# A change to a kernel

A Trainium2 kernel in Tile for eight cores. Each change is traced through the code before it is run; then its result is given, and at the end why.

## The inputs

From the reference program:

~~~python
kernel_name = 'mk_metaformer_d2_conv_nchw128_67af74'
~~~

The reference program's inputs, by name, type and shape, before any split over the cores:

~~~text
x: bfloat16 [4, 128, 128, 128]
L0_conv_w_off: bfloat16 [18, 128, 3, 3]
L0_conv_w_conv: bfloat16 [128, 128, 3, 3]
L0_ffn_router_w: bfloat16 [128, 8]
L0_ffn_router_b: bfloat16 [8]
L0_ffn_expert_w: bfloat16 [8, 128, 128]
L0_ffn_expert_b: bfloat16 [8, 128]
L1_conv_alphas: bfloat16 [128, 128]
L1_conv_betas: bfloat16 [128, 128]
L1_ffn_gate_w: bfloat16 [64, 128]
L1_ffn_gate_b: bfloat16 [64]
L1_ffn_weight1: bfloat16 [64, 129, 512]
L1_ffn_weight2: bfloat16 [64, 513, 128]
~~~

## The kernel

This version passes the check below. Parts that the changes do not touch are left out, as marked.

~~~python
import heapq
from contextlib import ExitStack
import concourse.bass as bass
import concourse.tile as tile
from concourse import mybir
from concourse.libnrt import ArmIdentity, get_dma_mask_from_physical
F32 = mybir.dt.float32
F16 = mybir.dt.float16
BF16 = mybir.dt.bfloat16
ALU = mybir.AluOpType
ACT = mybir.ActivationFunctionType
AX = mybir.AxisListType
I32 = mybir.dt.int32
U32 = mybir.dt.uint32
_STAGE = 4
_FAR = -16.0
NB = 9
NJ = 11
GW = 132
XW = 136
def input_shard_spec():
    ex = ("core_a", "core_b", "hbm")
    return {"L1_ffn_weight1": (ex, None, None), "L1_ffn_weight2": (ex, None, None)}
def kernel(tc, ins, outs):
    nc = tc.nc
    es = ExitStack()
    with es:
        _body(tc, nc, ins, outs, es)
def _affine_eq(nc, t, base, pattern, cm, fill):
    nc.gpsimd.affine_select(out=t, in_=t, compare_op=ALU.not_equal, fill=fill,
                            base=base, pattern=pattern, channel_multiplier=cm)
def _body(tc, nc, ins, outs, es):
    out = outs[0]
    x = ins["x"]
    pid = nc.partition_id()
    half = nc.snap(pid % 2) if hasattr(nc, "snap") else pid % 2
    img = nc.snap(pid // 2) if hasattr(nc, "snap") else pid // 2
    const = es.enter_context(tc.tile_pool(name="const", bufs=1))
    big = es.enter_context(tc.tile_pool(name="big", bufs=1))
    PSUM = bass.MemoryType.PSUM
    nc.scalar.preload_act_table_set("natural_log_exp_and_others")
    x1 = big.tile([128, 65 * 128], F16, name="x1", tag="A")
    ident = const.tile([128, 128], F16, name="ident")
    cmat = const.tile([128, 128], F16, name="cmat")
    ones = const.tile([128, 1], BF16, name="ones")
    epsc = const.tile([128, 2], F32, name="epsc")
    CE = const.tile([128, 8, 128], F16, name="CE")
    CR = const.tile([128, 8], F16, name="CR")
    rb8 = const.tile([128, 8], F32, name="rb8")
    EB = const.tile([128, 128], F16, name="EB")
    CA = const.tile([128, 128], F16, name="CA")
    GC = const.tile([128, 64], F16, name="GC")
    R = const.tile([128, 128], F16, name="R")
    wgt8 = const.tile([128, 8], F32, name="wgt8")
    identb = const.tile([128, 128], BF16, name="identb")
    gate_groups = [range(0, 4), range(4, 8), range(8, 12), range(12, 17)]
    rows_of = [(4 * c, 4) for c in range(16)] + [(64, 1)]
    dr = es.enter_context(tc.tile_pool(name="dr", bufs=1, space=bass.MemoryType.DRAM))
    gds = [dr.tile([n, 2, 8, 128], F16, name=f"gd{c}") for c, (l0, n) in enumerate(rows_of)]
    def gate_group(cs, pool, psum, dma=nc.sync):
        l0 = rows_of[cs[0]][0]
        T = sum(rows_of[c][1] for c in cs)
        st = {}
        def t3(name, n=8):
            return pool.tile([128, T, n], F32, name=name, tag=f"{name}_{T}")
        def qa(c):
            r0, n = rows_of[c]
            xc = psum()
            nc.tensor.matmul(xc[:, 0:128 * n], cmat[:], x1[:, r0 * 128:(r0 + n) * 128], start=True, stop=True)
            def later():
                sq = pool.tile([128, 512], BF16, name="gsq")
                nc.scalar.activation(out=sq[:, 0:128 * n], in_=xc[:, 0:128 * n], func=ACT.Square)
                st[c] = sq
            return later
        def qb(c):
            r0, n = rows_of[c]
            if "ls" not in st:
                st["ls"] = t3("ls", 9)
            sm = psum()
            smv = sm[:, 0:n * 9].rearrange("p (t k) -> p t k", k=9)
            for t in range(n):
                nc.tensor.matmul(smv[:, t, 0:1], st[c][:, 128 * t:128 * t + 128], ones[:], start=True, stop=True)
                nc.tensor.matmul(smv[:, t, 1:9], x1[:, (r0 + t) * 128:(r0 + t + 1) * 128], CR[:], start=True, stop=True)
            return lambda: nc.vector.tensor_copy(out=st["ls"][:, r0 - l0:r0 - l0 + n, :], in_=smv)
        def g2():
            rs = t3("rs", 1)
            nc.scalar.activation(out=rs[:], in_=st["ls"][:, :, 0:1], func=ACT.Ln, bias=epsc[:, 1:2])
            nc.scalar.activation(out=rs[:], in_=rs[:], func=ACT.Exp, scale=-0.5)
            st["rs"] = rs
        def g3():
            v = nc.vector
            wbc = wgt8[:].unsqueeze(1).to_broadcast([128, T, 8])
            bc = [128, T, 8]
            lo = t3("lo")
            v.tensor_tensor(out=lo[:], in0=st["ls"][:, :, 1:9], in1=st["rs"][:].to_broadcast(bc), op=ALU.mult)
            v.tensor_tensor(out=lo[:], in0=lo[:], in1=rb8[:].unsqueeze(1).to_broadcast(bc), op=ALU.add)
            m1 = t3("m1", 1)
            v.tensor_reduce(out=m1[:], in_=lo[:], axis=AX.X, op=ALU.max)
            lc = t3("lc")
            v.tensor_tensor(out=lc[:], in0=lo[:], in1=m1[:].to_broadcast(bc), op=ALU.subtract)
            oh, cur, mx = [], lc, None
            for r in range(2):
                eq = t3("eq")
                if r == 0:
                    v.scalar_tensor_tensor(out=eq[:], in0=cur[:], scalar=0.0, in1=wbc, op0=ALU.is_equal, op1=ALU.mult)
                else:
                    mx = t3("mx", 1)
                    v.tensor_reduce(out=mx[:], in_=cur[:], axis=AX.X, op=ALU.max)
                    v.tensor_tensor(out=eq[:], in0=cur[:], in1=mx[:].to_broadcast(bc), op=ALU.is_equal)
                    v.tensor_tensor(out=eq[:], in0=eq[:], in1=wbc, op=ALU.mult)
                wm = t3("wm", 1)
                v.tensor_reduce(out=wm[:], in_=eq[:], axis=AX.X, op=ALU.max)
                o = t3(f"oh{r}")
                v.tensor_tensor(out=o[:], in0=eq[:], in1=wm[:].to_broadcast(bc), op=ALU.is_equal)
                oh.append(o)
                if r == 0:
                    l2 = t3("lo")
                    v.scalar_tensor_tensor(out=l2[:], in0=o[:], scalar=-1e30, in1=lc[:], op0=ALU.mult, op1=ALU.add)
                    cur = l2
            st["oh"], st["mx"] = oh, mx
        def g4():
            e2 = t3("e2", 1)
            nc.scalar.activation(out=e2[:], in_=st["mx"][:], func=ACT.Exp)
            st["e2"] = e2
        def g5():
            e2, oh = st["e2"], st["oh"]
            den = t3("den", 1)
            nc.vector.tensor_scalar(out=den[:], in0=e2[:], scalar1=1.0, scalar2=None, op0=ALU.add)
            nc.vector.reciprocal(out=den[:], in_=den[:])
            bc = [128, T, 8]
            ga = t3("ga")
            v = nc.gpsimd
            v.tensor_tensor(out=ga[:], in0=oh[1][:], in1=e2[:].to_broadcast(bc), op=ALU.mult)
            v.tensor_tensor(out=ga[:], in0=ga[:], in1=oh[0][:], op=ALU.add)
            gc = pool.tile([128, T, 2, 8], F16, name="gc", tag=f"gc_{T}")
            v.tensor_tensor(out=ga[:], in0=ga[:], in1=den[:].to_broadcast(bc), op=ALU.mult)
            v.tensor_copy(out=gc[:, :, 1], in_=ga[:])
            v.tensor_tensor(out=gc[:, :, 0], in0=ga[:], in1=st["rs"][:].to_broadcast(bc), op=ALU.mult)
            st["gc"] = gc
        def g6(j):
            n = min(8, T - 8 * j)
            gtp = psum(F16)
            nc.tensor.transpose(gtp[0:16 * n, 0:128], st["gc"][:, 8 * j:8 * j + n].rearrange("p t a e -> p (t a e)"), ident[:])
            def later():
                gt = pool.tile([128, 128], F16, name="gt")
                nc.vector.tensor_copy(out=gt[0:16 * n, :], in_=gtp[0:16 * n, 0:128])
                for c in cs:
                    r0, m = rows_of[c]
                    o = r0 - l0 - 8 * j
                    if 0 <= o < n:
                        dma.dma_start(out=gds[c][:].rearrange("t a e w -> (t a e) w"), in_=gt[16 * o:16 * (o + m), :])
            return later
        return ([(lambda c=c: qa(c)) for c in cs], [(lambda c=c: qb(c)) for c in cs],
                [g2, g3, g4, g5] + [(lambda j=j: g6(j)) for j in range((T + 7) // 8)])
    order = [7, 8, 9, 6, 10, 5, 11, 4, 12, 3, 16, 13, 2, 14, 1, 15, 0]
    NPRE = 2
    pre = es.enter_context(tc.tile_pool(name="pre", bufs=1))
    gTs = [pre.tile([128, 512], F16, name=f"gT{i}") for i in range(4)]
    gbpre = [pre.tile([128, 4, 8, 128], F16, name=f"gbp{i}") for i in range(NPRE)]
    def gate_load(c, gb):
        n = rows_of[c][1]
        nc.sync.dma_start(out=gb[:, 0:n].rearrange("p t e w -> p t (e w)"),
                          in_=gds[c][:, 0].rearrange("t e w -> t (e w)").partition_broadcast(128))
        nc.sync.dma_start(out=gTs[order.index(c) % 4][0:8, 0:128 * n].rearrange("e (t w) -> e t w", w=128),
                          in_=gds[c][:, 1].rearrange("t e w -> e t w"))
    def prefetch():
        for i in range(NPRE):
            gate_load(order[i], gbpre[i])
    with ExitStack() as ph:
        xp = ph.enter_context(tc.tile_pool(name="xp", bufs=1))
        ph0 = ph
        ph = ph0.enter_context(ExitStack())
        wk = ph.enter_context(tc.tile_pool(name="wk", bufs=2))
        gp = ph.enter_context(tc.tile_pool(name="gp", bufs=3))
        ps_s = ph.enter_context(tc.tile_pool(name="ps_s", bufs=2, space=PSUM))
        ps_g = ph.enter_context(tc.tile_pool(name="ps_g", bufs=2, space=PSUM))
        ps_m = ph.enter_context(tc.tile_pool(name="ps_m", bufs=2, space=PSUM))
        xrs = [xp.tile([128, 40, 128], BF16, name=f"xr{s}") for s in range(2)]
        wo_raw = gp.tile([18, 128 * 9], BF16, name="wo_raw", tag="xpt")
        wc_raw = gp.tile([128, 128 * 9], BF16, name="wc_raw", tag="xpt")
        def xload(s, r0, n, src):
            nc.sync.dma_start(out=xrs[s][:, r0:r0 + n, :],
                              in_=x[bass.ds(img, 1), :, bass.ds(src, n), :].rearrange("o c r w -> (o c) r w"))
        xload(0, 0, 8, 93 - half * 64)
        nc.sync.dma_start(out=wo_raw[:], in_=ins["L0_conv_w_off"][:, :, :, :].rearrange("o c a b -> o (c a b)"))
        xload(0, 8, 27, 101 - half * 64)
        xload(0, 35, 5, half * 64)
        nc.sync.dma_start(out=wc_raw[:], in_=ins["L0_conv_w_conv"][:, :, :, :].rearrange("o c a b -> o (c a b)"))
        nc.vector.memset(ident[:], 0.0)
        _affine_eq(nc, ident[:], 0, [[-1, 128]], 1, 1.0)
        nc.vector.tensor_scalar(out=cmat[:], in0=ident[:], scalar1=-1.0 / 128, scalar2=None, op0=ALU.add)
        nc.vector.tensor_copy(out=identb[:], in_=ident[:])
        hsel = xp.tile([128, 2], F32, name="hsel")
        nc.vector.memset(hsel[:, 0:1], 0.0)
        nc.vector.memset(hsel[:, 1:2], 1.0)
        hflag = xp.tile([128, 1], F32, name="hflag")
        nc.sync.dma_start(out=hflag[:], in_=hsel[:, bass.ds(half, 1)])
        xload(1, 0, 3, 125 - half * 64)
        xload(1, 3, 37, half * 64)
        nc.vector.memset(ones[:], 1.0 / 128)
        nc.vector.memset(epsc[:, 0:1], 1e-6)
        nc.vector.memset(epsc[:, 1:2], 1e-5)
        woff = xp.tile([128, 9, 32], F16, name="woff")
        nc.vector.memset(woff[:], 0.0)
        xns, offs, ocs = [], [], []
        for s in range(2):
            xn = xp.tile([128, 40, XW], F16, name=f"xn{s}")
            nc.gpsimd.memset(xn[:, :, 0:3], 0.0)
            nc.gpsimd.memset(xn[:, :, 131:XW], 0.0)
            xns.append(xn)
            off = xp.tile([96, 33, GW], F16, name=f"off{s}")
            nc.gpsimd.memset(off[:, :, 128:GW], 0.0)
            offs.append(off)
            oc = xp.tile([96, 36, GW], F16, name=f"oc{s}")
            if s == 0:
                nc.vector.memset(oc[:, 0:12, :], 0.0)
            ocs.append(oc)
        c012 = xp.tile([1, 3, 4, GW], F16, name="c012")
        c0, c1, c2 = (c012[:, q] for q in range(3))
        nc.gpsimd.iota(c0, pattern=[[1, 4], [0, GW]], base=0, channel_multiplier=0,
                       allow_small_or_imprecise_dtypes=True)
        nc.gpsimd.iota(c1.rearrange("p r (j c) -> p r j c", c=12), pattern=[[0, 4], [0, 11], [1, 12]], base=0,
                       channel_multiplier=0, allow_small_or_imprecise_dtypes=True)
        nc.vector.memset(c2, 1.0)
        def center_consts(oc, b0, b1):
            for q, c in enumerate((c0, c1, c2)):
                nc.sync.dma_start(out=oc[9 + q:10 + q].rearrange("p (b r) w -> p b (r w)", r=4)[:, b0:b1],
                                  in_=c.rearrange("p r w -> p (r w)").unsqueeze(1).to_broadcast([1, b1 - b0, 4 * GW]))
        center_consts(ocs[0], 0, 3)
        for s, (a0, a1) in ((0, (35, 40)), (1, (0, 3))):
            nc.vector.tensor_scalar(out=xrs[s][:, a0:a1, :], in0=xrs[s][:, a0:a1, :],
                                    scalar1=hflag[:, 0:1], scalar2=None, op0=ALU.mult)
        wcv = xp.tile([128, 9, 128], F16, name="wcv")
        p2 = ps_m.tile([128, 9, 18], BF16, name="m_ps")
        for k in range(9):
            nc.tensor.transpose(p2[:, k, :], wo_raw[:, k::9], identb[0:18, 0:18])
        for d in range(2):
            nc.vector.tensor_copy(out=woff[:, :, 16 * d:16 * d + 9], in_=p2[:, :, d::2])
        def conv_weights():
            for k0 in (0, 5):
                n = 5 if k0 == 0 else 4
                p = ps_m.tile([128, 5, 128], BF16, name="m_ps")
                for k in range(n):
                    nc.tensor.transpose(p[:, k, :], wc_raw[:, k0 + k::9], identb[:])
                nc.vector.tensor_copy(out=wcv[:, k0:k0 + n, :], in_=p[:, 0:n, :])
        er = gp.tile([128, 8, 128], BF16, name="er", tag="G")
        rr = xp.tile([128, 8], BF16, name="rr")
        rbr = xp.tile([128, 8], BF16, name="rbr")
        ebr = xp.tile([8, 128], BF16, name="ebr")
        agr = gp.tile([128, 256], BF16, name="agr", tag="G")
        alr, gwr = agr[:, 0:128], agr[0:64, 128:256]
        def prep_loads():
            nc.sync.dma_start(out=er[:], in_=ins["L0_ffn_expert_w"][:, :, :].rearrange("e d c -> d e c"))
            nc.sync.dma_start(out=rr[:], in_=ins["L0_ffn_router_w"][:, :])
            nc.sync.dma_start(out=rbr[:], in_=ins["L0_ffn_router_b"][:].partition_broadcast(128))
            nc.sync.dma_start(out=ebr[:], in_=ins["L0_ffn_expert_b"][:, :])
            nc.sync.dma_start(out=alr, in_=ins["L1_conv_alphas"][:, :])
            nc.sync.dma_start(out=gwr, in_=ins["L1_ffn_gate_w"][:, :])
        def prep_weights():
            for hh in range(2):
                p = ps_m.tile([128, 4, 128], F32, name="m_ps")
                nc.tensor.matmul(p[:], cmat[:], er[:, 4 * hh:4 * hh + 4, :], start=True, stop=True)
                nc.vector.tensor_copy(out=CE[:, 4 * hh:4 * hh + 4, :], in_=p[:])
            p = ps_m.tile([128, 8], F32, name="m_ps")
            nc.tensor.matmul(p[:], cmat[:], rr[:], start=True, stop=True)
            nc.vector.tensor_copy(out=CR[:], in_=p[:])
            nc.vector.tensor_copy(out=rb8[:], in_=rbr[:])
            nc.gpsimd.memset(EB[:], 0.0)
            nc.vector.tensor_copy(out=EB[0:8, :], in_=ebr[:])
            for src, dst, m in ((alr, CA, 128), (gwr, GC, 64)):
                p = ps_m.tile([128, 128], F32, name="m_ps")
                nc.tensor.matmul(p[:, 0:m], src, identb[0:m, 0:m], start=True, stop=True)
                t_ = wk.tile([128, 128], F16, name="wtmp")
                nc.vector.tensor_copy(out=t_[:, 0:m], in_=p[:, 0:m])
                p = ps_m.tile([128, 128], F32, name="m_ps")
                nc.tensor.matmul(p[:, 0:m], cmat[:], t_[:, 0:m], start=True, stop=True)
                nc.vector.tensor_copy(out=dst[:], in_=p[:, 0:m])
            nc.gpsimd.memset(R[:], 0.0)
            _affine_eq(nc, R[:], -128, [[1, 128]], 1, 1.0)
            nc.gpsimd.memset(R[0:1, 0:1], 1.0)
            nc.gpsimd.iota(wgt8[:], pattern=[[-1, 8]], base=8, channel_multiplier=0,
                           allow_small_or_imprecise_dtypes=True)
        argw, sel = [], []
        for g, nt in ((0, 5), (1, 4)):
            full = xp.tile([96, (120, 114)[g]], F16, name=f"argw{g}")
            a = full[:, 0:24 * nt].rearrange("p (t j) -> p t j", j=24)
            v = xp.tile([96, nt, 24], F16, name=f"argv{g}")
# ... lines 288 to 304 left out
        amin = xp.tile([114, 528], F16, name="amin")
        nc.gpsimd.memset(amin[96:114, :], 0.0)
        for g, nt in ((0, 5), (1, 4)):
            s_ = xp.tile([24 * nt, nt, 128], F16, name=f"sel{g}")
# ... lines 309 to 315 left out
        def ln_units(i):
            s, b = bands[i]
            u = []
            for h in ((0, 1) if b == 0 else (b + 1,)):
                def ua(h=h):
                    xc = (ps_g.tile([128, 512], F32, name="g_ps") if i < 4 else ps_m.tile([128, 512], F32, name="m_ps"))
                    nc.tensor.matmul(xc[:], cmat[:], xrs[s][:, 4 * h:4 * h + 4, :], start=True, stop=True)
                    sq = wk.tile([128, 512], BF16, name="sq")
                    nc.scalar.activation(out=sq[:], in_=xc[:], func=ACT.Square)
                    lnst[s, h] = [sq, None]
                    def later():
                        xcs = wk.tile([128, 512], F16, name="xcs")
                        nc.vector.tensor_copy(out=xcs[:], in_=xc[:])
                        lnst[s, h][1] = xcs
                    return later
                def ub(h=h):
                    sq, xcs = lnst[s, h]
                    vp = ps_m.tile([128, 4], F32, name="m_ps")
                    for t in range(4):
                        nc.tensor.matmul(vp[:, t:t + 1], sq[:, 128 * t:128 * t + 128], ones[:], start=True, stop=True)
                    def later():
                        rs = wk.tile([128, 4], F32, name="rs")
                        nc.scalar.activation(out=rs[:], in_=vp[:], func=ACT.Ln, bias=epsc[:, 0:1])
                        r16 = wk.tile([128, 4], F16, name="r16")
                        nc.scalar.activation(out=r16[:], in_=rs[:], func=ACT.Exp, scale=-0.5)
                        lnst[s, h].append(r16)
                    return later
                def uc(h=h):
                    sq, xcs, r16 = lnst.pop((s, h))
                    rb = (ps_s.tile([128, 512], F32, name="s_ps") if i < 3 else ps_m.tile([128, 512], F32, name="m_ps"))
                    for t in range(4):
                        nc.tensor.matmul(rb[:, 128 * t:128 * t + 128], r16[:, t:t + 1].to_broadcast([128, 128]),
                                         ident[:], start=True, stop=True)
                    return lambda: nc.vector.tensor_tensor(
                        out=xns[s][:, 4 * h:4 * h + 4, 3:131], in0=rb[:].rearrange("p (r w) -> p r w", r=4),
                        in1=xcs[:].rearrange("p (r w) -> p r w", r=4), op=ALU.mult)
                u += [ua, ub, uc]
            return u
        def off_units(i):
# ... lines 355 to 359 left out
            def uo():
                op = ps_m.tile([96, 4, 128], F32, name="m_ps")
                for kx in range(3):
                    for ky in range(3):
                        nc.tensor.matmul(op[32 * ky:32 * ky + 32, 0:n, :], woff[:, 3 * ky + kx, :],
                                         xns[s][:, y + ky + 2:y + ky + 2 + n, kx + 2:kx + 130],
                                         start=(kx == 0), stop=(kx == 2))
                return lambda: nc.vector.tensor_copy(out=offs[s][:, y:y + n, 0:128], in_=op[:, 0:n, :])
            def us():
                for k in range(9):
                    ky, kx = k // 3, k % 3
                    o0, i0, w = (ky + y) * GW + kx, y * GW, n * GW - 4
                    eng = (nc.sync, nc.scalar, nc.gpsimd)[k % 3] if s == 0 and b < 1 else (nc.sync, nc.scalar)[k % 2] if s == 0 and b < 2 else nc.sync
                    eng.dma_start(out=ocs[s][:].rearrange("q r w -> q (r w)")[k:k + 81:16, o0:o0 + w],
                                  in_=offs[s][:].rearrange("q r w -> q (r w)")[k:k + 81:16, i0:i0 + w])
            return [uo, us]
        def band_rows(i):
            s, b = bands[i]
            return min(4, 34 + s - 4 * b)
        def pre_units(i):
# ... lines 380 to 382 left out
            def args(g):
                m = (120, 114)[g]
                L = wk.tile([120, 528], F16, name=f"L{g}")
                ap = ps_s.tile([128, 2, 512], F32, name="s_ps")
                for hh in range(nh):
                    nc.tensor.matmul(ap[0:m, hh, 0:264], argw[g][:],
                                     ocs[s][:, 4 * b + 2 * hh:4 * b + 2 * hh + 2, :], start=True, stop=True)
                t1 = wk.tile([120, 2, 264], F32, name="t1")
                nc.scalar.activation(out=t1[0:m, 0:nh], in_=ap[0:m, 0:nh, 0:264], func=ACT.Abs)
                (nc.vector if i < 2 else nc.gpsimd).tensor_scalar(out=t1[0:m, 0:nh], in0=t1[0:m, 0:nh], scalar1=1.0 - 2.0 ** -24, scalar2=0.0,
                                        op0=ALU.min, op1=ALU.max)
                lgs[i][g] = (L, t1)
            def logs(g):
                m = (120, 114)[g]
                L, t1 = lgs[i][g]
                nc.scalar.activation(out=L[0:m, :].rearrange("p (h w) -> p h w", h=2)[:, 0:nh], in_=t1[0:m, 0:nh],
                                     func=ACT.Ln, scale=-1.0, bias=1.0)
                lgs[i][g] = L
                if g == 1:
                    n = 264 * nh
                    nc.vector.tensor_tensor(out=amin[96:114, 0:n], in0=amin[96:114, 0:n], in1=L[96:114, 0:n], op=ALU.min)
            xw = wk.tile([128, NJ, 8, 16], F16, name="xw")
            xpt = gp.tile([128, NJ, 128], F16, name="xpt", tag="xpt")
            xpts[i] = xpt
            def win():
                base = xns[s][:, 4 * b:4 * b + 8, 0:16]
                src = bass.AP(tensor=base.tensor, offset=base.offset, ap=[list(base.ap[0]), [12, NJ], [XW, 8], [1, 16]])
                nc.gpsimd.tensor_copy(out=xw[:], in_=src)
            def tps(j0, j1):
                tp = ps_m.tile([128, 6, 128], F16, name="m_ps")
                for j in range(j0, j1):
                    nc.tensor.transpose(tp[:, j - j0, :], xw[:, j].rearrange("p a b -> p (a b)"), ident[:])
                return lambda: nc.vector.tensor_copy(out=xpt[:, j0:j1, :], in_=tp[:, 0:j1 - j0, :])
            return [lambda: args(0), win, lambda: args(1), lambda: tps(0, 6), lambda: tps(6, NJ), lambda: logs(0), lambda: logs(1)]
        def sel_unit(i, k):
            if k == 0:
                S_new = wk.tile([128, 9, 4, GW], F16, name="S", tag="S")
# ... lines 420 to 422 left out
            sp = ps_s.tile([128, 2, 512], F32, name="s_ps")
# ... lines 424 to 429 left out
        def smp_unit(i, j):
            if j == 0:
                G_new = gp.tile([128, 9, 4, GW], F16, name="G", tag="G")
                Gs[i] = G_new
            gq = ps_g.tile([128, 9, 4, 12], F32, name="g_ps")
            nr = band_rows(i)
            n = min(12, 130 - 12 * j)
            nc.tensor.matmul(gq[:, :, 0:nr, 0:n], xpts[i][:, j, :], Ss[i][:, :, 0:nr, 12 * j:12 * j + n], start=True, stop=True)
            if j in (5,):
                nc.scalar.copy(out=Gs[i][:, :, 0:nr, 12 * j:12 * j + n], in_=gq[:, :, 0:nr, 0:n])
            else:
                nc.vector.tensor_copy(out=Gs[i][:, :, 0:nr, 12 * j:12 * j + n], in_=gq[:, :, 0:nr, 0:n])
        def conv_unit(i, hb):
            s, b = bands[i]
# ... lines 444 to 447 left out
            def u():
                cp = ps_m.tile([128, 2, 128], F32, name="m_ps")
# ... lines 450 to 466 left out
        ET = mybir.EngineType
        ph.enter_context(tc.manual_schedule(engines={ET.Activation}))
        gw = ph.enter_context(tc.tile_pool(name="gw", bufs=1))
        def m_psum(dt=F32):
            return ps_m.tile([128, 512], dt, name="m_ps")
        seq = []
        def second_segment():
            z = xp.tile([128, 1], F16, name="z")
            nc.gpsimd.tensor_scalar(out=z[:], in0=wcv[:, 8, 0:1], scalar1=0.0, scalar2=0.0, op0=ALU.min, op1=ALU.max)
            zs.append(z)
        zs = []
        def zfill(t, n):
            nc.gpsimd.tensor_copy(out=t, in_=zs[0][0:t.shape[0], :].to_broadcast([t.shape[0], n]))
        def zrows(s, j):
            zfill(ocs[s][:, 4 * j:4 * j + 4, :].rearrange("p r w -> p (r w)"), 4 * GW)
            center_consts(ocs[s], j, j + 1)
# ... lines 483 to 488 left out
        for t in range(-4, nbands + 3):
# ... lines 490 to 494 left out
            if ok(t + 1):
                for q, f in zip((0.3, 0.32, 0.45, 0.55, 0.65, 0.8, 0.93), pre_units(t + 1)):
                    seq.append((t + q, 2, f))
            if ok(t - 3):
# ... lines 499 to 501 left out
            if ok(t + 2):
                seq += [(t + q, 4, f) for q, f in zip((0.1, 0.2), off_units(t + 2))]
            if ok(t + 4):
                l = ln_units(t + 4)
# ... lines 506 to 511 left out
        QA = 4.03
        for cs in gate_groups[:-1]:
            ua, ub, uc = gate_group(cs, gw, m_psum)
            for c, fa, fb_ in zip(cs, ua, ub):
                t = 9 * (c // 8) + c % 8 + QA
                seq += [(t, 7, fa), (t + 0.45, 7, fb_)]
            t += 0.95
            seq += [(t + d, 7, f) for d, f in zip((0.0, 0.15, 0.9, 1.0, 1.8, 1.9, 2.0), uc)]
        flag = xp.tile([1, 1], I32, name="flag")
        def far():
            am1 = xp.tile([114, 1], F16, name="am1")
            nc.vector.tensor_reduce(out=am1[96:114, :], in_=amin[96:114, :], axis=AX.X, op=ALU.min)
            fp = m_psum()
            nc.tensor.matmul(fp[0:1, 0:18], am1[96:114, :], ident[96:114, 96:114], start=True, stop=True)
            def later():
                fm = xp.tile([1, 1], F32, name="fm")
                nc.vector.tensor_reduce(out=fm[:], in_=fp[0:1, 0:18], axis=AX.X, op=ALU.min)
                nc.vector.tensor_scalar(out=flag[:], in0=fm[:], scalar1=_FAR, scalar2=None, op0=ALU.is_lt)
            return later
# ... lines 531 to 542 left out
                n_ += 1
        ph.close()
        fv = nc.values_load(flag[0:1, 0:1], min_val=0, max_val=1)
        with tc.If(fv > 0):
            _exact_conv(tc, nc, x, img, x1, xrs, xns, woff, wcv, hflag, cmat, ident, epsc, dr, gate_groups, gate_group)
            prefetch()
    if _STAGE == 1:
        _gather(tc, nc, x1[:, 0:8192], out)
        return
    p2 = es.enter_context(tc.tile_pool(name="big2", bufs=1))
    x2 = p2.tile([128, 65 * 128], F16, name="x2", tag="x2")
    x3 = p2.tile([128, 8192], F16, name="x3")
    P = p2.tile([128, 4096], F16, name="P")
    pst = ExitStack()
    ps = pst.enter_context(tc.tile_pool(name="ps", bufs=4, space=PSUM))
    ps1 = pst.enter_context(tc.tile_pool(name="ps1", bufs=1, space=PSUM))
    psa = pst.enter_context(tc.tile_pool(name="psa", bufs=2, space=PSUM))
    fst = ExitStack()
    fz = fst.enter_context(tc.tile_pool(name="fz", bufs=1))
    wk = fst.enter_context(tc.tile_pool(name="mwk", bufs=2))
    z3T = fz.tile([128, 64, 128], F16, name="z3T")
    L = fz.tile([128, 4096], F32, name="L")
    m8 = fz.tile([128, 8, 8], F32, name="m8")
    s8 = fz.tile([128, 8], F32, name="s8")
    def W(shape, dt=F32):
        return ps.tile(shape, dt, name="w")
    def rstd(src, n, eps):
        nt = n // 128
        xc = W([128, 512])
        nc.tensor.matmul(xc[:, 0:n], cmat[:], src, start=True, stop=True)
        sq = wk.tile([128, 512], BF16, name="sq")
        nc.scalar.activation(out=sq[:, 0:n], in_=xc[:, 0:n], func=ACT.Square)
        return sq
    def stat4(src, eps):
        sq = rstd(src, 512, eps)
        vp = ps1.tile([128, 4], F32, name="sm")
        for t in range(4):
            nc.tensor.matmul(vp[:, t:t + 1], sq[:, 128 * t:128 * t + 128], ones[:], start=True, stop=True)
        rs = wk.tile([128, 4], F32, name="rs4")
        nc.scalar.activation(out=rs[:], in_=vp[:], func=ACT.Ln, bias=epsc[:, eps:eps + 1])
        r16 = wk.tile([128, 4], F16, name="r16", bufs=8)
        nc.scalar.activation(out=r16[:], in_=rs[:], func=ACT.Exp, scale=-0.5)
        return r16
    ET = mybir.EngineType
    MAN = {ET.SP}
    gbs = dict(zip(order, gbpre))
    def moe_load(c):
        gbs[c] = fz3.tile([128, 4, 8, 128], F16, name="gb")
        gate_load(c, gbs[c])
    def moe_apply(c):
        gb, gT = gbs.pop(c), gTs[order.index(c) % 4]
        l0, nt = rows_of[c]
        n = 128 * nt
        c0 = l0 * 128
        acc = psa.tile([128, 512], F32, name="acc")
        nc.tensor.matmul(acc[:, 0:n], ident[:], x1[:, c0:c0 + n], start=True, stop=False)
        nc.tensor.matmul(acc[:, 0:n], EB[:], gT[:, 0:n], start=False, stop=False)
        for e0 in (0, 4):
            xg = wk.tile([128, 4, 512], F16, name="xg")
            nc.vector.tensor_tensor(
                out=xg[:, :, 0:n].rearrange("p e (t w) -> p e t w", w=128),
                in0=x1[:, c0:c0 + n].rearrange("p (t w) -> p t w", w=128).unsqueeze(1).to_broadcast([128, 4, nt, 128]),
                in1=gb[:, 0:nt, e0:e0 + 4, :].rearrange("p t e w -> p e t w"), op=ALU.mult)
            for e in range(4):
                nc.tensor.matmul(acc[:, 0:n], CE[:, e0 + e, :], xg[:, e, 0:n], start=False, stop=(e0 + e == 7))
        nc.scalar.copy(out=x2[:, c0:c0 + n], in_=acc[:, 0:n])
    def l1_chunk(q):
        src = x2[:, (61 - 4 * q) * 128:(65 - 4 * q) * 128]
        r16 = stat4(src, 0)
        Yp = W([128, 4, 128])
        for t in range(4):
            nc.tensor.matmul(Yp[:, t, :], src[:, 128 * t:128 * t + 128], CA[:], start=True, stop=True)
        Y = wk.tile([128, 4, 128], F16, name="Y", bufs=4)
        nc.vector.tensor_tensor(out=Y[:], in0=Yp[:], in1=r16[:].unsqueeze(2).to_broadcast([128, 4, 128]), op=ALU.mult)
        return Y
    def l1_combine(q, Y):
        op = psa.tile([128, 512], F32, name="acc")
        nc.tensor.matmul(op[:], ident[:], x2[:, 512 * q:512 * q + 512], start=True, stop=False)
        for i in range(4):
            nc.tensor.matmul(op[:, 128 * i:128 * i + 128], Y[:, 3 - i, :], R[:], start=False, stop=(i == 3))
        nc.scalar.copy(out=x3[:, 512 * q:512 * q + 512], in_=op[:])
    def ffn_pair(q):
        lp = ps1.tile([128, 512], F32, name="lp")
        cs = (q, 15 - q)
        r16s = [stat4(x3[:, 512 * c:512 * c + 512], 1) for c in cs]
        for h, c in enumerate(cs):
            nc.tensor.matmul(lp[64 * h:64 * h + 64, :], GC[:], x3[:, 512 * c:512 * c + 512], start=True, stop=True)
        return lambda: ffn_rest(q, cs, lp, r16s)
    def ffn_rest(q, cs, lp, r16s):
        rbp = W([128, 512])
        for t in range(4):
            for h in range(2):
                nc.tensor.matmul(rbp[64 * h:64 * h + 64, 128 * t:128 * t + 128],
                                 r16s[h][:, t:t + 1].to_broadcast([128, 64]), ident[:], start=True, stop=True)
        rb = wk.tile([128, 512], F16, name="rb")
        nc.scalar.copy(out=rb[:], in_=rbp[:])
        Lq = L[:, 512 * q:512 * q + 512]
        nc.vector.tensor_tensor(out=Lq, in0=lp[:], in1=rb[:], op=ALU.mult)
        nc.vector.max(out=m8[:, q, :], in_=Lq)
        nm = wk.tile([128, 1], F32, name="nm")
        nc.vector.tensor_scalar(out=nm[:], in0=m8[:, q, 0:1], scalar1=-1.0, scalar2=None, op0=ALU.mult)
        nc.scalar.activation(out=P[:, 512 * q:512 * q + 512], in_=Lq, func=ACT.Exp, bias=nm[:, 0:1], accum_out=s8[:, q:q + 1])
        for h, c in enumerate(cs):
            ct = W([128, 4, 128])
            for t in range(4):
                nc.tensor.matmul(ct[:, t, :], x3[:, 512 * c + 128 * t:512 * c + 128 * t + 128], cmat[:], start=True, stop=True)
            nc.vector.tensor_tensor(out=z3T[:, 32 * h + 4 * q:32 * h + 4 * q + 4, :], in0=ct[:],
                                    in1=r16s[h][:].unsqueeze(2).to_broadcast([128, 4, 128]), op=ALU.mult)
    w1 = fz.tile([128, 8, 512], BF16, name="w1")
    w2 = fz.tile([128, 8, 4, 128], BF16, name="w2")
    b1r = fz.tile([32, 128], BF16, name="b1r")
    b2r = fz.tile([8, 128], BF16, name="b2r")
    b1 = fz.tile([128, 32], F32, name="b1")
    b2 = fz.tile([128, 8], F32, name="b2")
    def load_ffn():
        nc.sync.dma_start(out=w1[:], in_=ins["L1_ffn_weight1"][:, 0:128, :].rearrange("e d h -> d e h"))
        for e in range(8):
            nc.sync.dma_start(out=w2[:, e], in_=ins["L1_ffn_weight2"][e, 0:512, :].rearrange("(m p) o -> p m o", p=128))
        for e in range(8):
            nc.sync.dma_start(out=b1r[4 * e:4 * e + 4, :], in_=ins["L1_ffn_weight1"][e, 128, :].rearrange("(m p) -> m p", p=128))
        nc.sync.dma_start(out=b2r[:], in_=ins["L1_ffn_weight2"][:, 512, :])
    def ffn_bias():
        for src, dst, m in ((b1r, b1, 32), (b2r, b2, 8)):
            p = W([128, 32])
            nc.tensor.matmul(p[:, 0:m], src[:], identb[0:m, 0:m], start=True, stop=True)
            nc.vector.tensor_copy(out=dst[:], in_=p[:, 0:m])
    done, l1s, l1d, ffs = set(), [], set(), []
    def ready_l1():
        return [q for q in range(16) if q not in l1s and {15 - q, 16 - q, q} <= done]
    with tc.manual_schedule(engines=MAN), tc.tile_pool(name="fz3", bufs=3) as fz3, tc.tile_pool(name="fzg", bufs=1) as fzg:
        ua, ub, uc = gate_group(gate_groups[-1], fzg, lambda dt=F32: W([128, 512], dt), nc.gpsimd)
        gq = [f for p in zip(ua, ub) for f in p] + uc
        for c in order[NPRE:3]:
            moe_load(c)
        GQ = 4
        combs, fas, fbs = [], [], []
        def comb(q, Y):
            l1_combine(q, Y)
            l1d.add(q)
            if 15 - q in l1d:
                fas.append(min(q, 15 - q))
        def flush(lst, f):
            todo, lst[:] = lst[:], []
            for a in todo:
                f(a)
        for i in range(len(order) + 3):
            if i + 3 < len(order):
                moe_load(order[i + 3])
            if i == len(order) - 3:
                load_ffn()
            if i < len(order):
                moe_apply(order[i])
                done.add(order[i])
            for f in gq[GQ * i:GQ * i + GQ]:
                r = f()
                if callable(r):
                    r()
            new = sorted(ready_l1(), key=lambda q: abs(q - 7.5))
            Ys = []
            for q in new:
                l1s.append(q)
                Ys.append((q, l1_chunk(q)))
            flush(combs, lambda a: comb(*a))
            combs += Ys
            flush(fbs, lambda f: f())
            flush(fas, lambda q: fbs.append(ffn_pair(q)))
        assert len(l1d) == 16 and not (combs or fas or fbs)
    if _STAGE == 2:
        fst.close(); _gather(tc, nc, x2[:, 0:8192], out); pst.close()
        return
    if _STAGE == 3:
        fst.close(); _gather(tc, nc, x3[:], out); pst.close()
        return
    pk = fz.tile([128, 9], F32, name="pk")
    nc.vector.max(out=pk[:, 0:8], in_=m8[:].rearrange("p a b -> p (a b)"))
    dq = fz.tile([128, 8], F32, name="dq")
    nc.vector.tensor_scalar(out=dq[:], in0=m8[:, :, 0], scalar1=pk[:, 0:1], scalar2=None, op0=ALU.subtract)
    nc.scalar.activation(out=dq[:], in_=dq[:], func=ACT.Exp)
    nc.vector.tensor_tensor(out=dq[:], in0=dq[:], in1=s8[:], op=ALU.mult)
    nc.vector.tensor_reduce(out=pk[:, 8:9], in_=dq[:], axis=AX.X, op=ALU.add)
    allp = fz.tile([128, 8, 9], F32, name="allp")
    with tc.collective(replica_groups=[list(range(8))], shared_outs=[allp[:]], sems=1) as cc:
        (recv,) = cc.sems
        cc.remote_dma_broadcast_einops(allp[:], pk[:], remote_sem=recv, repeat="R p f -> S p R f")
        cc.wait_inc(recv, 16, acquire=[allp[:]])
    perm = []
    for h in range(2):
        pm = fz.tile([128, 2, 64], F32, name=f"perm{h}")
        nc.gpsimd.memset(pm[:], 0.0)
        _affine_eq(nc, pm[:], -64 * h, [[0, 2], [-1, 64]], 1, 1.0)
        perm.append(pm)
    oeh = [p2.tile([128, 128], F16, name=f"oe{h}") for h in range(2)]
    for o in oeh:
        nc.gpsimd.memset(o[:], 0.0)
    mine = fz.tile([128, 2, 9], F32, name="mine")
    nc.vector.tensor_copy(out=mine[:], in_=allp[:, bass.ds(img * 2, 2), :])
    cp = W([128, 2, 18])
    for h in range(2):
        nc.tensor.matmul(cp[:, h, :], perm[h][:].rearrange("p a b -> p (a b)"),
                         mine[:].rearrange("p a b -> p (a b)"), start=True, stop=True)
    cand = fz.tile([128, 4, 9], F32, name="cand")
    nc.vector.tensor_copy(out=cand[:], in_=cp[:].rearrange("p h (g v) -> p (h g) v", v=9))
    t8 = fz.tile([128, 8], F32, name="t8")
    nc.vector.max(out=t8[:], in_=cand[:, :, 0:8])
    dm = fz.tile([128, 4], F32, name="dm")
    nc.vector.tensor_scalar(out=dm[:], in0=cand[:, :, 0], scalar1=t8[:, 0:1], scalar2=None, op0=ALU.subtract)
    nc.scalar.activation(out=dm[:], in_=dm[:], func=ACT.Exp)
    nc.vector.tensor_tensor(out=dm[:], in0=dm[:], in1=cand[:, :, 8], op=ALU.mult)
    Z = fz.tile([128, 1], F32, name="Z")
    nc.vector.tensor_reduce(out=Z[:], in_=dm[:], axis=AX.X, op=ALU.add)
    nc.scalar.activation(out=Z[:], in_=Z[:], func=ACT.Ln)
    nmz = fz.tile([128, 1], F32, name="nmz")
    nc.vector.scalar_tensor_tensor(out=nmz[:], in0=Z[:], scalar=-1.0, in1=t8[:, 0:1], op0=ALU.mult, op1=ALU.subtract)
    s8f = fz.tile([128, 8], F32, name="s8f")
    nc.scalar.activation(out=s8f[:], in_=m8[:, :, 0], func=ACT.Exp, bias=nmz[:, 0:1])
    dg = fz.tile([128, 8, 128], F16, name="dg")
    for q0, q1, eng in ((0, 2, nc.vector), (2, 8, nc.gpsimd)):
        eng.tensor_tensor(out=dg[:, q0:q1], in0=ident[:].unsqueeze(1).to_broadcast([128, q1 - q0, 128]),
                          in1=s8f[:, q0:q1].unsqueeze(2).to_broadcast([128, q1 - q0, 128]), op=ALU.mult)
    pool_s = fz.tile([128, 8, 8], F32, name="pool_s")
    pool_r = fz.tile([128, 8, 8], F32, name="pool_r")
    pp = psa.tile([128, 64], F32, name="acc")
    for q in range(8):
        sl = slice(512 * q, 512 * q + 512)
        nc.vector.scalar_tensor_tensor(out=P[:, sl], in0=L[:, sl], scalar=t8[:, 7:8], in1=P[:, sl],
                                       op0=ALU.is_ge, op1=ALU.mult)
        tp = W([128, 4, 128])
        for t in range(4):
            nc.tensor.matmul(tp[:, t, :], P[:, 512 * q + 128 * t:512 * q + 128 * t + 128], dg[:, q], start=True, stop=True)
        PT = wk.tile([128, 4, 128], F16, name="PT", bufs=4)
        if q in (4, 6):
            nc.vector.tensor_copy(out=PT[:], in_=tp[:])
        else:
            nc.scalar.copy(out=PT[:], in_=tp[:])
        for t in range(4):
            for h in range(2):
                nc.tensor.matmul(pp[:], z3T[:, 32 * h + 4 * q + t, :], PT[:, t, 64 * h:64 * h + 64],
                                 start=(q == 0 and t == 0 and h == 0), stop=(q == 7 and t == 3 and h == 1))
        if q < 5:
            nc.gpsimd.tensor_scalar(out=P[:, sl], in0=P[:, sl], scalar1=s8f[:, q:q + 1], scalar2=None, op0=ALU.mult)
    ffn_bias()
    gl = fz.tile([128, 1], F16, name="gl")
    nc.scalar.activation(out=gl[:], in_=s8f[:, 0:1], func=ACT.Gelu)
    nc.vector.tensor_copy(out=pool_s[:].rearrange("p a b -> p (a b)"), in_=pp[:])
    s8g = fz.tile([128, 8], F32, name="s8g")
    nc.vector.tensor_copy(out=s8g[:], in_=s8f[:])
    with tc.collective(replica_groups=[list(range(8))], shared_outs=[pool_r[:]], sems=1) as cc:
        (recv,) = cc.sems
        cc.remote_dma_broadcast_einops(pool_r[:], pool_s[:], remote_sem=recv, rearrange="R p S f -> S p R f")
        cc.wait_inc(recv, 16, acquire=[pool_r[:]])
    for q in range(5, 8):
        nc.scalar.mul(P[:, 512 * q:512 * q + 512], P[:, 512 * q:512 * q + 512], s8g[:, q:q + 1])
    pl = fz.tile([128, 8, 4], F16, name="pl")
    pv = pool_r[:].rearrange("p (b two) e -> p two e b", two=2)
    nc.vector.tensor_tensor(out=pl[:], in0=pv[:, 0], in1=pv[:, 1], op=ALU.add)
    hp = psa.tile([128, 32, 4], F32, name="acc")
    for e in range(8):
        for m in range(4):
            nc.tensor.matmul(hp[:, 4 * e + m, :], w1[:, e, 128 * m:128 * m + 128], pl[:, e, :], start=True, stop=True)
    hs = fz.tile([128, 32, 4], F32, name="hs")
    nc.vector.tensor_tensor(out=hs[:], in0=hp[:], in1=b1[:].unsqueeze(2).to_broadcast([128, 32, 4]), op=ALU.add)
    h16 = fz.tile([128, 32, 4], F16, name="h16")
    nc.scalar.activation(out=h16[:], in_=hs[:], func=ACT.Gelu)
    op2 = psa.tile([128, 8, 4], F32, name="acc")
    for e in range(8):
        for m in range(4):
            nc.tensor.matmul(op2[:, e, :], w2[:, e, m, :], h16[:, 4 * e + m, :], start=(m == 0), stop=(m == 3))
    o16 = fz.tile([128, 4, 8], F16, name="o16")
    nc.vector.tensor_tensor(out=o16[:].rearrange("p b e -> p e b"), in0=op2[:],
                            in1=b2[:].unsqueeze(2).to_broadcast([128, 8, 4]), op=ALU.add)
    oall = fz.tile([128, 8, 4, 8], F16, name="oall")
    with tc.collective(replica_groups=[list(range(8))], shared_outs=[oall[:]], sems=1) as cc:
        (recv,) = cc.sems
        cc.remote_dma_broadcast_einops(oall[:].rearrange("p r b e -> p r (b e)"), o16[:].rearrange("p b e -> p (b e)"),
                                       remote_sem=recv, repeat="R p f -> S p R f")
        cc.wait_inc(recv, 16, acquire=[oall[:]])
    omy = fz.tile([128, 2, 8, 8], F16, name="omy")
    osrc = oall[:, :, bass.ds(img, 1), :].rearrange("p r b e -> p (b r) e")
    for h in range(2):
        nc.vector.tensor_copy(out=omy[:, h], in_=osrc)
    otp = W([128, 128], F16)
    nc.tensor.transpose(otp[:], omy[:].rearrange("p h r e -> p (h r e)"), ident[:])
    for h in range(2):
        nc.vector.tensor_copy(out=oeh[h][64 * h:64 * h + 64, :], in_=otp[64 * h:64 * h + 64, :])
    fst.close()
    fb = p2.tile([128, 8192], BF16, name="fb", tag="x2")
    def update(c):
        h, q = (0, c) if c < 8 else (1, 15 - c)
        u = W([128, 512])
        if c % 2:
            nc.tensor.matmul(u[:], ident[:], x3[:, 512 * c:512 * c + 512], start=True, stop=False)
        nc.tensor.matmul(u[:], oeh[h][:], P[:, 512 * q:512 * q + 512], start=(c % 2 == 0), stop=True)
        if c % 2:
            nc.scalar.copy(out=fb[:, 512 * c:512 * c + 512], in_=u[:])
        else:
            nc.vector.tensor_tensor(out=fb[:, 512 * c:512 * c + 512], in0=u[:], in1=x3[:, 512 * c:512 * c + 512], op=ALU.add)
    for c in range(16):
        update(c)
    with tc.tile_pool(name="fin", bufs=1) as fin:
        _send(tc, nc, fin, fb, out)
    pst.close()
def _gather(tc, nc, src, out):
    with tc.tile_pool(name="fin", bufs=1) as fin:
        fb = fin.tile([128, 8192], BF16, name="fb")
        nc.vector.tensor_copy(out=fb[:], in_=src)
        _send(tc, nc, fin, fb, out)
def _exact_conv(tc, nc, x, img, x1, xrs, xns, woff, wcv, hflag, cmat, ident, epsc, dr, gate_groups, gate_group):
    PSUM = bass.MemoryType.PSUM
    zn = dr.tile([128 * 128, 128], F16, name="zn")
    with tc.tile_pool(name="sl", bufs=1) as sl, tc.tile_pool(name="slp", bufs=1, space=PSUM) as slp:
        kc = sl.tile([128, 2, 9], F32, name="kc")
# ... lines 854 to 857 left out
        row = sl.tile([128, 1], F32, name="row")
        with tc.For_i(0, 128, 1) as r:
            xl = sl.tile([128, 128], BF16, name="xl")
            nc.sync.dma_start(out=xl[:], in_=x[bass.ds(img, 1), :, bass.ds(r, 1), :].rearrange("o c r w -> (o c) (r w)"))
            ct = slp.tile([128, 128], F32, name="ct")
            nc.tensor.matmul(ct[:], xl[:], cmat[:], start=True, stop=True)
            sq = sl.tile([128, 128], F32, name="sq")
            va = sl.tile([128, 1], F32, name="va")
# ... lines 866 to 868 left out
            z = sl.tile([128, 128], F16, name="z")
# ... lines 870 to 872 left out
        def t(name, dt=F32):
            return sl.tile([128, 2, 9], dt, name=name)
        for s in range(2):
            v.tensor_scalar(out=row[:], in0=hflag[:], scalar1=(-64.0, 64.0)[s], scalar2=(96.0, 0.0)[s],
                            op0=ALU.mult, op1=ALU.add)
            with tc.For_i(0, 32 + s, 1) as i:
                op = slp.tile([128, 32], F32, name="op")
# ... lines 880 to 905 left out
                wc = sl.tile([128, 4, 9], F32, name="wc")
                ic = sl.tile([128, 4, 9], F32, name="ic")
                idx = sl.tile([128, 4, 9], U32, name="idx")
# ... lines 909 to 915 left out
                cp = slp.tile([128, 128], F32, name="cp")
                for k in range(9):
                    acc = sl.tile([128, 128], F32, name=f"acc{k % 2}")
                    for q in range(4):
                        g = sl.tile([128, 128], F16, name=f"g{(4 * k + q) % 8}")
# ... lines 921 to 928 left out
                    a16 = sl.tile([128, 128], F16, name="a16")
                    v.tensor_copy(out=a16[:], in_=acc[:])
                    tp = slp.tile([128, 128], F16, name="tp")
                    nc.tensor.transpose(tp[:], a16[:], ident[:])
                    at = sl.tile([128, 128], F16, name="at")
# ... lines 934 to 937 left out
        for cs in gate_groups[:-1]:
            ua, ub, uc = gate_group(cs, sl, lambda dt=F32: slp.tile([128, 512], dt, name="gps"))
            for f in [f for pr in zip(ua, ub) for f in pr] + uc:
                r_ = f()
                if callable(r_):
                    r_()
def _rank0_of(arm):
    full = int(arm)
    for k in range(full - full % 8, full - full % 8 + 8):
        a = ArmIdentity(k, n=512)
        if a.logical % 8 == 0:
            return a
    raise AssertionError(arm)
def _gather(tc, nc, src, out):
    with tc.tile_pool(name="fin", bufs=1) as fin:
        fb = fin.tile([128, 8192], BF16, name="fb")
        nc.vector.tensor_copy(out=fb[:], in_=src)
        _send(tc, nc, fin, fb, out)
def _send(tc, nc, fin, fb, out):
    cuts = list(range(0, 2048, 512)) + list(range(2048, 8193, 1024))
    NP = len(cuts) - 1
    ev = [fin.tile([128, 7, cuts[q + 1] - cuts[q]], BF16, name=f"ev{q}") for q in range(NP)]
    def store(q, r, ap):
        im, h = r // 2, r % 2
        row = ((96 if h == 0 else 32) + cuts[q] // 128) % 128
        n = (cuts[q + 1] - cuts[q]) // 128
        nc.sync.dma_start(out=out[im, :, row:row + n, :], in_=ap.rearrange("p (r w) -> p r w", w=128))
# ... lines 965 to 990 left out
~~~

## The check

Each version is built for the chip and then run in the instruction-level simulator with its race detector on. The run must end, and the outputs must be finite and agree with the reference within bounds. A version can fail by a data race, a semaphore race, a deadlock, NaN or inf, wrong values, a read of memory that it has not written, or a refusal by the build. The simulator fills memory that was never written with NaN and refuses most reads of bytes that still belong to an earlier tile. Tile gives a tile its slot at its first write; tiles of one tag take their slots in the order in which the code first writes them, while other ready work may be reordered; a deadlock over slots is found when the kernel is built.

## Change 1, to the kernel above

~~~diff
--- before.py
+++ after.py
@@ -671,10 +671,10 @@
         return [q for q in range(16) if q not in l1s and {15 - q, 16 - q, q} <= done]
     with tc.manual_schedule(engines=MAN), tc.tile_pool(name="fz3", bufs=3) as fz3, tc.tile_pool(name="fzg", bufs=1) as fzg:
         ua, ub, uc = gate_group(gate_groups[-1], fzg, lambda dt=F32: W([128, 512], dt), nc.gpsimd)
-        gq = [f for p in zip(ua, ub) for f in p] + uc
+        gq = {0: [ua[0], ub[0], ua[1], ub[1]], 1: [ua[2], ub[2], ua[3], ub[3]], 2: [ua[4], ub[4]] + uc[0:2],
+              3: uc[2:3], 4: uc[3:4], 6: uc[4:]}
         for c in order[NPRE:3]:
             moe_load(c)
-        GQ = 4
         combs, fas, fbs = [], [], []
         def comb(q, Y):
             l1_combine(q, Y)
@@ -693,7 +693,7 @@
             if i < len(order):
                 moe_apply(order[i])
                 done.add(order[i])
-            for f in gq[GQ * i:GQ * i + GQ]:
+            for f in gq.get(i, []):
                 r = f()
                 if callable(r):
                     r()
~~~

### Trace

1. The hunks, in order.
 - Hunk 1a: the flat list `gq` becomes a dict keyed by iteration, holding 0: two qa/qb pairs, 1: two pairs, 2: the last pair plus `uc[0:2]`, 3: `uc[2:3]`, 4: `uc[3:4]`, 6: `uc[4:]`. It touches the `fzg` tiles, the PSUM tag `w`, and the DRAM tiles `gds[12]` to `gds[16]`.
 - Hunk 1b: `GQ = 4` is removed.
 - Hunk 2: the slice `gq[GQ * i:GQ * i + GQ]` becomes `gq.get(i, [])`.

2. Is every unit still issued once? `gate_groups[-1]` is range(12, 17), five chunks, so `ua` and `ub` hold 5 each. T = 4+4+4+4+1 = 17. `uc` holds g2, g3, g4, g5 and (17+7)//8 = 3 copies of g6, 7 in all. The dict holds 4+4+4+1+1+3 = 17 units, and 10+7 = 17. Key 6 lies inside range(20). Nothing is dropped or repeated.

3. Is `GQ` read elsewhere in the printed code? Its only use was the slice in hunk 2, so no name error follows.

4. Old placement: i=0 and i=1 ran four qa/qb pairs, i=2 ran the fifth pair, g2 and g3, i=3 ran g4, g5, g6(0), g6(1), and i=4 ran g6(2). New placement: g4 at 3, g5 at 4, all g6 at 6. The order inside the group is kept, so `st["mx"]`, `st["e2"]`, `st["rs"]` and `st["gc"]` are each set before they are used.

5. Do the `fzg` tiles (bufs=1) suffer from the longer life? `gc`, `rs`, `oh0` and `oh1` have tags of their own in that pool and no other writer comes in between. The second `lo` reuse lies inside g3, which did not move relative to its readers. `gt` has one slot; each g6 writes it by `tensor_copy` and then DMAs it out on `nc.gpsimd`, and the next write waits on those reads as before.

6. PSUM: each g6 takes one `w` tile (4 buffers) and its `later()` runs at once through `if callable(r): r()`, so the tile is evacuated before the next unit. No `w` tile stays open over an iteration.

7. Who reads the DRAM tiles that g6 writes, and when? The only writer of `gds[c]` is g6: `dma.dma_start(out=gds[c][:]...`. With `l0` = 48:
 - g6(0): o = r0-48 with n = 8, so chunk 12 (o=0) and chunk 13 (o=4).
 - g6(1): chunks 14 and 15.
 - g6(2): n = 1, chunk 16.
 
 The readers are the two DMAs in `gate_load`, called by `moe_load(order[i + 3])` at the top of iteration i.

8. Trips of the loop with `order = [7, 8, 9, 6, 10, 5, 11, 4, 12, 3, 16, 13, 2, 14, 1, 15, 0]`:
 - before the loop: `moe_load(9)`, whose `gds[9]` comes from the group 8..11.
 - i=0: loads 6. i=1: 10. i=2: 5. i=3: 11. i=4: 4.
 - i=5: loads order[8] = 12.
 - i=6: loads order[9] = 3, then runs g6(0), g6(1), g6(2).
 - i=7: loads 16. i=8: 13. i=10: 14. i=12: 15. i=13: order[16] = 0, the last load.
 
 Chunks 16, 13, 14 and 15 are read after iteration 6 and their writes precede them in the trace.

9. Is `gds[12]` written before i=5 by some other line? The main-segment groups are `gate_groups[:-1]`, covering 0 to 11. The printed tail of `_exact_conv` also uses `gate_groups[:-1]`. `prefetch()` only reads chunks 7 and 8. The rest of `_exact_conv` is partly left out, but it lies under the `tc.If` and its printed gate loop stops at chunk 11. So nothing printed writes `gds[12]` before i=5; previously g6(0) at i=3 did.

10. Could dependency tracking repair the order? Tracking follows traced accesses: the load at i=5 has no earlier writer to wait for. The write at i=6 is the later access and would have to wait for that read (WAR), not the reverse. SP is also under `manual_schedule`, so the load holds its place on that queue. The load into `gb` and `gTs[0]` (index 8 % 4 = 0) therefore takes bytes of a DRAM tile never written. `moe_apply(12)` at i=8 would multiply `x1` by them, and the NaN fill would spread into `x2` rows 48 to 51; the read itself comes first.

11. Forecast: slots, PSUM and operands close. The fault is certain on every schedule: `gds[12]` is loaded one iteration before its only writer is issued. A read of never-written memory is expected first, with NaN in the output only as its consequence.

Verdict before the run: it reads memory that it has not written, or goes out of bounds (chance of passing: 3 in 100).

### Result

The version produced NaN or inf.

~~~text
concourse.bass_interp.WorkerFailure: Worker process crashed during simulation: 1 (exit code 1), 2 (exit code 1), 3 (exit code 1), 4 (exit code 1), 5 (exit code 1), 6 (exit code 1), 7 (exit code 1), 8 (exit code 1)
Worker 1 raised bass_rust.NonfiniteError: gd12_168 has 524288 nan elements, 100%
(The other workers' errors are in this exception's `raised`, and on stderr.)
~~~

## Trying a fix

Steps 8 to 10 found it. `gd12_168` is `gds[12]`; 524288 is 4 * 8 * 128 elements broadcast to 128 partitions, `gate_load`'s first DMA. Key 6 sets it off. The repair needs g6(0) by i=4; g6(1) and g6(2) can stay at 6, before the i=7 load.

~~~diff
--- before.py
+++ after.py
@@ -673,5 +673,5 @@
         ua, ub, uc = gate_group(gate_groups[-1], fzg, lambda dt=F32: W([128, 512], dt), nc.gpsimd)
         gq = {0: [ua[0], ub[0], ua[1], ub[1]], 1: [ua[2], ub[2], ua[3], ub[3]], 2: [ua[4], ub[4]] + uc[0:2],
-              3: uc[2:3], 4: uc[3:4], 6: uc[4:]}
+              3: uc[2:3], 4: uc[3:5], 6: uc[5:]}
         for c in order[NPRE:3]:
             moe_load(c)
~~~

`uc[3:5]` issues g5 and g6(0) at i=4, so `gds[12]` and `gds[13]` have their writer before the SP load at i=5, which then waits for it. Chunks 16, 14 and 15 are written at i=6 and first loaded at i=7, 10 and 12. All 17 units still run once, in order. The remaining risk is a slot cycle over the tags `w` or `gt` with SP in manual order; each g6 frees its tile at once, so it weighs little. Chance of passing: 94 in 100.

The patched version passed the check.

The run confirms that g6(0) at i=4, traced before the i=5 load, cures the fault, with no slot deadlock; the patched version was not run on a chip. The patch adds no barrier: it issues g6(0) earlier, so that the load has a write to wait for. It gives up the change's gap between g5 and g6(0), now both at i=4, and keeps g6(1) and g6(2) at i=6.

## Why change 1 failed

The deciding rule is how Tile tracks accesses, as step 10 applies it: a load can wait only for a write traced before it, and a write traced later waits for the read instead. Before the change g6(0) was issued at i=3, so the load at the top of i=5 had a writer to wait for.

On a chip (not run) the order would be the same: `moe_apply(12)` would multiply `x1` by stale DRAM bytes and put wrong values in `x2` rows 48 to 51, so a chip is harmed too.

The trace in hindsight. The forecast was right about the cause. Steps 8 to 10 decided it, placing the load at i=5, the writer at i=6, and the dependency as write after read. Recounted, their indices hold: 16 is loaded at i=7, 13 at i=8, 14 at i=10, 15 at i=12. The patched version passed with g6(1) and g6(2) still at i=6, which agrees with them.

What missed is the kind of failure named in step 11 and in the verdict, a report of a read of never-written memory: the check reported NaN in the DRAM tile itself. That NaN would spread to the output was not tested, because the run stopped at this report. Step 9 rested in part on left-out lines of `_exact_conv`; the 100% NaN shows that no finite value had been written to the half of the tile that the first DMA reads, which agrees with the step. No second fault was named, and none showed in the patched version.

To carry over. When producer units are moved to later iterations of a software-pipelined loop, list for each buffer the iteration of its write and of its prefetch load, including whether the load stands before the units in the same iteration.
